# A change to a kernel

A Trainium2 kernel in raw Bass. Each change is traced through the code before it is run; then its result is given, and at the end why.

## The inputs

The reference program's inputs, by name, type and shape:

~~~text
dense_ctx: float32 [1024, 16]
ids: int32 [1024, 32]
tbl_0: float32 [1250, 64]
tbl_1: float32 [12500, 64]
tbl_2: float32 [12500, 64]
tbl_3: float32 [125000, 64]
tbl_4: float32 [125000, 64]
tbl_5: float32 [12500, 64]
tbl_6: float32 [125000, 64]
tbl_7: float32 [1250, 64]
tbl_8: float32 [1000, 64]
tbl_9: float32 [12500, 64]
tbl_10: float32 [1000, 64]
tbl_11: float32 [12500, 64]
tbl_12: float32 [1250, 64]
tbl_13: float32 [1000, 64]
tbl_14: float32 [12500, 64]
tbl_15: float32 [1250, 64]
tbl_16: float32 [1000, 64]
tbl_17: float32 [12500, 64]
tbl_18: float32 [1000, 64]
tbl_19: float32 [1250, 64]
tbl_20: float32 [1250, 64]
tbl_21: float32 [1000, 64]
tbl_22: float32 [1000, 64]
tbl_23: float32 [12500, 64]
tbl_24: float32 [1000, 64]
tbl_25: float32 [1250, 64]
tbl_26: float32 [1250, 64]
tbl_27: float32 [1250, 64]
tbl_28: float32 [1000, 64]
tbl_29: float32 [1000, 64]
tbl_30: float32 [1000, 64]
tbl_31: float32 [1000, 64]
W_top1: float32 [208, 512]
b_top1: float32 [512]
W_top2: float32 [512, 256]
b_top2: float32 [256]
W_top3: float32 [256, 1]
L0_rec_W1: float32 [128, 1024]
L0_rec_b1: float32 [128]
L0_rec_W2: float32 [128, 2048]
L0_rec_b2: float32 [128]
~~~

## The kernel

This version passes the check below.

~~~python
import concourse.bass as bass
from concourse import mybir
from contextlib import ExitStack
B = 1024
F = 32
D = 64
O = 128
H = 64
DENSE = 16
HID1, HID2 = 512, 256
P = 128
CB = 8
N = CB * D
CHUNKS = B // CB
PAIRS = CHUNKS // 2
BT = B // P
GS = P // F
PAIR_GATHERS = 2 * CB // GS
WRAP = F + F // 2
ROW = B * D
SH = P // F
K1 = (F // 2) // SH
HALF = F // 2
GH, GM = 16, 8
NI, NJ = H // GH, F // GM
PLAIN, SPLIT = (0, 2), (1, 3)
SPLIT_J = (NJ, NJ - 1)
REM = 2 * HALF
def build_dlrm(nc, a):
    fp32 = mybir.dt.float32
    fp32r = mybir.dt.float32r
    i32 = mybir.dt.int32
    ALU = mybir.AluOpType
    ACT = mybir.ActivationFunctionType
    ctx = ExitStack()
    with ctx:
        def sb(name, shape, dt=fp32):
            return ctx.enter_context(nc.sbuf_tensor(name, shape, dt))
        def ps(name, shape):
            return ctx.enter_context(nc.psum_tensor(name, shape, fp32))
        def sem(name):
            return ctx.enter_context(nc.semaphore(name))
        emb = nc.dram_tensor("emb_rows", [WRAP, ROW], fp32, kind="Internal")
        ids_n = sb("ids_n", [PAIRS, GS, PAIR_GATHERS, F], i32)
        ids_f = sb("ids_f", [PAIRS, PAIR_GATHERS, F * GS])
        table_row = sb("table_row", [P, 1])
        idx_all = sb("idx_all", [P, PAIR_GATHERS, PAIRS], i32)
        idx = sb("idx", [P, PAIR_GATHERS], i32)
        gathered = sb("gathered", [P, PAIR_GATHERS, D])
        w1T = sb("w1T", [P, K1, O])
        w1remT = [sb(f"w1remT_{s}", [3 * REM, O], fp32r) for s in range(2)]
        w2T = sb("w2T", [P, len(PLAIN) * NJ, O])
        w2full = sb("w2full", [P, O])
        w2hi = sb("w2hi", [P, len(SPLIT) * NJ, O], fp32r)
        w2lo = sb("w2lo", [P, len(SPLIT) * NJ, O], fp32r)
        w16hi = sb("w16hi", [P, HALF], fp32r)
        bias1 = sb("bias1", [P, 1])
        bias2 = sb("bias2", [P, 1])
        ident = sb("ident", [P, P])
        h0 = [sb(f"h0_{s}", [P, N]) for s in range(2)]
        h0shift = [sb(f"h0shift_{s}", [P, K1, N]) for s in range(2)]
        rem_a = sb("rem_a", [REM, N])
        rem_b = sb("rem_b", [REM, N])
        rem_prod = sb("rem_prod", [REM, N])
        rem_parts = sb("rem_parts", [3 * REM, N], fp32r)
        prod1 = [sb(f"prod1_{s}", [P, K1, N]) for s in range(2)]
        x1 = [sb(f"x1_{s}", [P, N]) for s in range(2)]
        x1rep = [sb(f"x1rep_{s}", [P, NI, N]) for s in range(2)]
        h0rep = [sb(f"h0rep_{s}", [P, NJ, N]) for s in range(2)]
        prod2 = [sb(f"prod2_{n}", [P, NJ, N]) for n in range(len(PLAIN))]
        prod2s = [sb(f"prod2s_{n}", [P, NJ, N]) for n in range(len(SPLIT))]
        prod2hi = [sb(f"prod2hi_{n}", [P, NJ, N], fp32r) for n in range(len(SPLIT))]
        prod2lo = [sb(f"prod2lo_{n}", [P, NJ, N], fp32r) for n in range(len(SPLIT))]
        z1 = sb("z1", [P, B])
        z2 = sb("z2", [P, B])
        dense_n = sb("dense_n", [P, BT, DENSE])
        denseT = sb("denseT", [DENSE, B])
        wt1a = sb("wt1a", [P, HID1])
        wt1b = sb("wt1b", [P, HID1])
        wt1c = sb("wt1c", [DENSE, HID1])
        wt2 = sb("wt2", [P, HID1 // P, HID2])
        wt3 = sb("wt3", [P, HID2 // P])
        bt1 = sb("bt1", [P, HID1 // P])
        bt2 = sb("bt2", [P, HID2 // P])
        hid1 = sb("hid1", [P, HID1 // P, N])
        hid2 = sb("hid2", [P, HID2 // P, N])
        y = sb("y", [1, B])
        acc1 = [ps(f"acc1_{s}", [P, N]) for s in range(2)]
        acc2 = [ps(f"acc2_{s}", [P, N]) for s in range(2)]
        tp = [ps(f"tp_{s}", [P, N]) for s in range(2)]
        weights_in = sem("weights_in")
        ids_in = sem("ids_in")
        ids_float = sem("ids_float")
        ids_turned = sem("ids_turned")
        idx_all_ready = sem("idx_all_ready")
        idx_ready = sem("idx_ready")
        lookups_begun = sem("lookups_begun")
        rows_gathered = sem("rows_gathered")
        emb_stored = sem("emb_stored")
        ident_zero = sem("ident_zero")
        ident_ready = sem("ident_ready")
        weights_grouped = sem("weights_grouped")
        weight_step = sem("weight_step")
        tp_filled = sem("tp_filled")
        tp_copied = sem("tp_copied")
        h0_in = [sem(f"h0_in_{s}") for s in range(2)]
        h0rep_in = [sem(f"h0rep_in_{s}") for s in range(2)]
        x1rep_in = [sem(f"x1rep_in_{s}") for s in range(2)]
        rem_in = sem("rem_in")
        rem_prod_ready = sem("rem_prod_ready")
        rem_hi_ready = sem("rem_hi_ready")
        prod1_ready = sem("prod1_ready")
        plain_ready = sem("plain_ready")
        split_ready = sem("split_ready")
        hi_ready = sem("hi_ready")
        lo_ready = sem("lo_ready")
        plain_used = sem("plain_used")
        split_used = sem("split_used")
        acc1_ready = sem("acc1_ready")
        x1_ready = sem("x1_ready")
        z2_ready = sem("z2_ready")
        hid1_mm = sem("hid1_mm")
        hid1_ready = sem("hid1_ready")
        hid2_mm = sem("hid2_mm")
        hid2_ready = sem("hid2_ready")
        y_mm = sem("y_mm")
        y_ready = sem("y_ready")
        y_stored = sem("y_stored")
        WEIGHT_DMAS = 12
        STORES = 16 * 2
        w1n = x1rep[0][:, 0:2, :].rearrange("o a n -> o (a n)")
        w2n = x1rep[1][:, :, :].rearrange("o a n -> o (a n)")
        w1fold = x1rep[0][:, 2, :]
        w16 = x1rep[0][:, 3, 0:HALF]
        w1rem = [x1rep[0][:, 3, P * (s + 1):P * (s + 1) + 3 * REM] for s in range(2)]
        w2r = prod2[0][:, :, :].rearrange("o i (j hm) -> o i j hm", j=NJ)
        transposes = [(w1fold[:, k * P:(k + 1) * P], P, w1T[:, k, :], None) for k in range(K1)]
        transposes += [(w1rem[s], 3 * REM, w1remT[s][:, :], None) for s in range(2)]
        for n, i in enumerate(PLAIN):
            transposes += [(w2r[:, i, j, :], P, w2T[:, NJ * n + j, :], None) for j in range(NJ)]
        for n, i in enumerate(SPLIT):
            transposes += [(w2r[:, i, j, :], P, w2hi[:, NJ * n + j, :], w2lo[:, NJ * n + j, :])
                           for j in range(SPLIT_J[n])]
        transposes += [(w2r[:, SPLIT[-1], NJ - 1, :], P, w2full[:, :], None)]
        transposes += [(dense_n[:, t, :], DENSE, denseT[:, t * P:(t + 1) * P], None) for t in range(BT)]
        def software_pipeline(eng, step):
            step(0, 0, 0, True, False)
            step(1, 0, 1, True, False)
            with eng.Fori(1, PAIRS - 1) as pair:
                step(2 * pair, pair, 0, False, False)
                step(2 * pair + 1, pair, 1, False, False)
            step(CHUNKS - 2, PAIRS - 1, 0, False, True)
            step(CHUNKS - 1, PAIRS - 1, 1, False, True)
        block = ctx.enter_context(nc.Block())
        @block.gpsimd
        def _(pool):
            nc.gpsimd.memset(ident[:, :], 0.0).then_inc(ident_zero, 1)
            pool.wait_ge(ident_zero, 1)
            nc.gpsimd.affine_select(out=ident[:, :], in_=ident[:, :], compare_op=ALU.not_equal, fill=1.0,
                                    base=0, pattern=[[-1, P]], channel_multiplier=1).then_inc(ident_ready, 1)
            pool.wait_ge(idx_all_ready, 1)
            with pool.Fori(0, PAIRS) as pair:
                nc.gpsimd.tensor_copy(idx[:, :].unsqueeze(2), idx_all[:, :, bass.ds(pair, 1)]).then_inc(idx_ready, 1)
                pool.wait_ge(idx_ready, pair + 1)
                pool.sem_inc(lookups_begun, 1)
                for g in range(PAIR_GATHERS):
                    nc.gpsimd.indirect_dma_start(
                        out=gathered[:, g, :], out_offset=None, in_=a["tables"],
                        in_offset=bass.IndirectOffsetOnAxis(ap=idx[:, g:g + 1], axis=0)).then_inc(rows_gathered, 16)
                pool.wait_ge(rows_gathered, 16 * PAIR_GATHERS * pair + 16 * PAIR_GATHERS)
                at = pair * (2 * N)
                for f0, nf in ((0, F), (F, WRAP - F)):
                    dst = bass.AP(emb, f0 * ROW + at, [[ROW, nf], [PAIR_GATHERS * D, GS], [1, PAIR_GATHERS * D]])
                    pool.dma_start(dst, gathered[0:nf * GS, :, :]).then_inc(emb_stored, 16)
                pool.wait_ge(emb_stored, STORES * pair + STORES)
        @block.sync
        def _(sp):
            sp.dma_start(ids_n[:, :, :, :], a["ids"].rearrange("(r q g) f -> r q g f", q=GS, g=PAIR_GATHERS)
                         ).then_inc(ids_in, 16)
            sp.dma_start(table_row[:, :], a["table_rows"]).then_inc(ids_in, 16)
            sp.dma_start(w1n, a["L0_rec_W1"]).then_inc(weights_in, 16)
            sp.dma_start(w2n, a["L0_rec_W2"]).then_inc(weights_in, 16)
            sp.dma_start(bias1[:, :], a["L0_rec_b1"].rearrange("(p one) -> p one", one=1)).then_inc(weights_in, 16)
            sp.dma_start(bias2[:, :], a["L0_rec_b2"].rearrange("(p one) -> p one", one=1)).then_inc(weights_in, 16)
            sp.dma_start(dense_n[:, :, :], a["dense_ctx"].rearrange("(t p) c -> p t c", p=P)).then_inc(weights_in, 16)
            sp.dma_start(wt1a[H:P, :], a["W_top1"][0:O - H, :]).then_inc(weights_in, 16)
            sp.dma_start(wt1b[:, :], a["W_top1"][O - H:2 * O - H, :]).then_inc(weights_in, 16)
            sp.dma_start(wt1c[:, :], a["W_top1"][2 * O - H:2 * O - H + DENSE, :]).then_inc(weights_in, 16)
            sp.dma_start(wt2[:, :, :], a["W_top2"].rearrange("(k p) n -> p k n", p=P)).then_inc(weights_in, 16)
            with nc.allow_non_contiguous_dma(reason="short columns of biases"):
                sp.dma_start(wt3[:, :], a["W_top3"].rearrange("(k p) one -> p (k one)", p=P)).then_inc(weights_in, 16)
                sp.dma_start(bt1[:, :], a["b_top1"].rearrange("(k p) -> p k", p=P)).then_inc(weights_in, 16)
                sp.dma_start(bt2[:, :], a["b_top2"].rearrange("(k p) -> p k", p=P)).then_inc(weights_in, 16)
            def load_h0(col, s):
                sp.dma_start(h0[s][:, :], bass.AP(emb, col, [[0, SH], [ROW, F], [1, N]])).then_inc(h0_in[s], 16)
                for k in range(K1):
                    src = bass.AP(emb, SH * k * ROW + col, [[ROW, SH], [ROW, F], [1, N]])
                    sp.dma_start(h0shift[s][:, k, :], src).then_inc(h0_in[s], 16)
            def load_rem(col):
                for t, f0 in ((rem_a, 0), (rem_b, HALF)):
                    src = bass.AP(emb, f0 * ROW + col, [[N, 2], [ROW, HALF], [1, N]])
                    sp.dma_start(t[:, :], src).then_inc(rem_in, 16)
            def load_h0rep(col, s):
                for j in range(NJ):
                    src = bass.AP(emb, GM * j * ROW + col, [[0, GH], [ROW, GM], [1, N]])
                    sp.dma_start(h0rep[s][:, j, :], src).then_inc(h0rep_in[s], 16)
            def replicate_x1(s):
                for i in range(NI):
                    src = x1[s][GH * i:GH * (i + 1), :].unsqueeze(1).to_broadcast([GH, GM, N])
                    sp.dma_start(x1rep[s][:, i, :], src).then_inc(x1rep_in[s], 16)
            sp.wait_ge(emb_stored, STORES)
            load_rem(0)
            load_h0(0, 0)
            load_h0(N, 1)
            load_h0rep(0, 0)
            load_h0rep(N, 1)
            sp.wait_ge(x1_ready, 1)
            replicate_x1(0)
            def step(c, pair, s, first, last):
                if not last and s == 0:
                    sp.wait_ge(emb_stored, STORES * pair + 2 * STORES)
                if first and s == 0:
                    sp.wait_ge(prod1_ready, 1)
                else:
                    sp.wait_ge(plain_ready, len(PLAIN) * c)
                if not last:
                    load_h0((c + 2) * N, s)
                    if s == 0:
                        load_rem((c + 2) * N)
                if not (last and s == 1):
                    sp.wait_ge(x1_ready, c + 2)
                    replicate_x1(1 - s)
                if not last:
                    sp.wait_ge(plain_ready, len(PLAIN) * c + len(PLAIN))
                    load_h0rep((c + 2) * N, s)
            software_pipeline(sp, step)
            sp.wait_ge(y_ready, 2)
            sp.dma_start(a["out"].rearrange("b one -> one b"), y[:, :]).then_inc(y_stored, 16)
            sp.wait_ge(y_stored, 16)
        @block.vector
        def _(dve):
            dve.wait_ge(ids_in, 32)
            nc.vector.tensor_copy(ids_f[:, :, :].rearrange("r g (f q) -> r g f q", q=GS),
                                  ids_n[:, :, :, :].rearrange("r q g f -> r g f q")).then_inc(ids_float, 1)
            dve.wait_ge(ids_turned, 1)
            nc.vector.tensor_scalar(idx_all[:, :, :], tp[0][:, 0:PAIR_GATHERS * PAIRS].rearrange(
                "p (g r) -> p g r", g=PAIR_GATHERS), table_row[:, :], None, ALU.add).then_inc(idx_all_ready, 1)
            dve.wait_ge(weights_in, 16 * WEIGHT_DMAS)
            for s in range(K1 * SH):
                for i0, n in ((0, F - s), (F - s, s)):
                    if n == 0:
                        continue
                    m0 = (i0 + s) % F
                    ij, ji = i0 * F + m0, m0 * F + i0
                    dst = w1fold[:, s * F + i0:s * F + i0 + n]
                    x = w1n[:, ij:ij + (n - 1) * (F + 1) + 1:F + 1]
                    if s == 0:
                        nc.vector.tensor_copy(dst, x)
                    else:
                        nc.vector.tensor_tensor(dst, x, w1n[:, ji:ji + (n - 1) * (F + 1) + 1:F + 1], ALU.add)
            ij, ji = HALF, HALF * F
            nc.vector.tensor_tensor(w16, w1n[:, ij:ij + (HALF - 1) * (F + 1) + 1:F + 1],
                                    w1n[:, ji:ji + (HALF - 1) * (F + 1) + 1:F + 1], ALU.add).then_inc(weight_step, 1)
            for s in range(2):
                last = nc.vector.memset(w1rem[s], 0.0)
            last.then_inc(weight_step, 1)
            dve.wait_ge(weight_step, 2)
            nc.vector.tensor_copy(w16hi[:, :], w16).then_inc(weight_step, 1)
            dve.wait_ge(weight_step, 3)
            for u in range(2):
                c0 = HALF * u
                nc.vector.tensor_copy(w1rem[u][:, c0:c0 + HALF], w16hi[:, :].bitcast(fp32))
                nc.vector.tensor_tensor(w1rem[u][:, REM + c0:REM + c0 + HALF], w16, w16hi[:, :].bitcast(fp32),
                                        ALU.subtract)
                nc.vector.tensor_copy(w1rem[u][:, 2 * REM + c0:2 * REM + c0 + HALF], w16hi[:, :].bitcast(fp32))
            for i in range(NI):
                for j in range(NJ):
                    src = w2n.rearrange("o (i hh jm) -> o i hh jm", i=NI, hh=GH)[:, i, :, GM * j:GM * (j + 1)]
                    last = nc.vector.tensor_copy(w2r[:, i, j, :].rearrange("o (hh mm) -> o hh mm", hh=GH), src)
            last.then_inc(weights_grouped, 1)
            parts = 0
            for n, (_, rows, dst, lo) in enumerate(transposes):
                dve.wait_ge(tp_filled, n + 1)
                src = tp[n % 2][0:rows, 0:P]
                if lo is None:
                    nc.vector.tensor_copy(dst, src).then_inc(tp_copied, 1)
                else:
                    parts += 1
                    nc.vector.tensor_copy(dst, src).then_inc(weight_step, 1)
                    dve.wait_ge(weight_step, 3 + parts)
                    nc.vector.tensor_tensor(lo, src, dst.bitcast(fp32), ALU.subtract).then_inc(tp_copied, 1)
            def remainder_products(pair):
                dve.wait_ge(rem_in, 32 * pair + 32)
                nc.vector.tensor_tensor(rem_prod[:, :], rem_a[:, :], rem_b[:, :], ALU.mult).then_inc(rem_prod_ready, 1)
            def products1(pair, s):
                dve.wait_ge(h0_in[s], 16 * (K1 + 1) * pair + 16 * (K1 + 1))
                return nc.vector.tensor_tensor(prod1[s][:, :, :], h0shift[s][:, :, :],
                                               h0[s][:, :].unsqueeze(1).to_broadcast([P, K1, N]), ALU.mult)
            def remainder_lo(pair):
                dve.wait_ge(rem_hi_ready, pair + 1)
                return nc.vector.tensor_tensor(rem_parts[2 * REM:3 * REM, :], rem_prod[:, :],
                                               rem_parts[0:REM, :].bitcast(fp32), ALU.subtract)
            remainder_products(0)
            products1(0, 0)
            remainder_lo(0).then_inc(prod1_ready, 1)
            def step(c, pair, s, first, last):
                if not last and s == 1:
                    dve.wait_ge(acc1_ready, c + 1)
                    remainder_products(pair + 1)
                    products1(pair + 1, 0)
                    remainder_lo(pair + 1).then_inc(prod1_ready, 1)
                elif s == 0:
                    if not first:
                        dve.wait_ge(acc1_ready, c)
                    products1(pair, 1).then_inc(prod1_ready, 1)
                dve.wait_ge(h0rep_in[s], 16 * NJ * pair + 16 * NJ)
                dve.wait_ge(x1rep_in[s], 16 * NI * pair + 16 * NI)
                def products2(dst, i):
                    return nc.vector.tensor_tensor(dst[:, :, :], h0rep[s][:, :, :],
                                                   x1rep[s][:, i, :].unsqueeze(1).to_broadcast([P, NJ, N]), ALU.mult)
                for n in range(2):
                    if not (first and s == 0):
                        dve.wait_ge(split_used, 2 * c + (n - 1))
                    products2(prod2s[n], SPLIT[n]).then_inc(split_ready, 1)
                    if not (first and s == 0):
                        dve.wait_ge(plain_used, 2 * c + (n - 1))
                    products2(prod2[n], PLAIN[n]).then_inc(plain_ready, 1)
                    dve.wait_ge(hi_ready, 2 * c + (n + 1))
                    m = SPLIT_J[n]
                    nc.vector.tensor_tensor(prod2lo[n][:, 0:m, :], prod2s[n][:, 0:m, :], prod2hi[n][:, 0:m, :].bitcast(fp32),
                                            ALU.subtract).then_inc(lo_ready, 1)
            software_pipeline(dve, step)
        @block.tensor
        def _(pe):
            pe.wait_ge(ident_ready, 1)
            pe.wait_ge(ids_float, 1)
            for g in range(PAIR_GATHERS):
                mm = nc.tensor.transpose(tp[0][:, g * PAIRS:(g + 1) * PAIRS], ids_f[:, g, :],
                                         ident[0:PAIRS, 0:PAIRS])
            mm.then_inc(ids_turned, 1)
            pe.wait_ge(idx_all_ready, 1)
            pe.wait_ge(weights_in, 16 * WEIGHT_DMAS)
            pe.wait_ge(weights_grouped, 1)
            for n, (src, rows, _, _) in enumerate(transposes):
                if n >= 2:
                    pe.wait_ge(tp_copied, n - 1)
                nc.tensor.transpose(tp[n % 2][0:rows, 0:P], src, ident[:, :]).then_inc(tp_filled, 1)
            pe.wait_ge(tp_copied, len(transposes))
            def layer1(s):
                for k in range(K1):
                    nc.tensor.matmul(acc1[s][:, :], w1T[:, k, :], prod1[s][:, k, :], start=(k == 0), stop=False)
                nc.tensor.matmul(acc1[s][:, :], w1remT[s][:, :], rem_parts[:, :],
                                 start=False, stop=True).then_inc(acc1_ready, 1)
            pe.wait_ge(prod1_ready, 1)
            layer1(0)
            def step(c, pair, s, first, last):
                if not (last and s == 1):
                    pe.wait_ge(prod1_ready, c + 2)
                    if not (first and s == 0):
                        pe.wait_ge(x1_ready, c)
                    layer1(1 - s)
                if not first:
                    pe.wait_ge(z2_ready, c - 1)
                for n in range(2):
                    pe.wait_ge(plain_ready, 2 * c + (n + 1))
                    for j in range(NJ):
                        mm = nc.tensor.matmul(acc2[s][:, :], w2T[:, NJ * n + j, :], prod2[n][:, j, :],
                                              start=(n == 0 and j == 0), stop=False)
                    mm.then_inc(plain_used, 1)
                    pe.wait_ge(lo_ready, 2 * c + (n + 1))
                    for j in range(NJ):
                        k = NJ * n + j
                        if j >= SPLIT_J[n]:
                            mm = nc.tensor.matmul(acc2[s][:, :], w2full[:, :], prod2s[n][:, j, :], start=False, stop=True)
                            continue
                        nc.tensor.matmul(acc2[s][:, :], w2lo[:, k, :], prod2hi[n][:, j, :], start=False, stop=False)
                        nc.tensor.matmul(acc2[s][:, :], w2hi[:, k, :], prod2lo[n][:, j, :], start=False, stop=False)
                        mm = nc.tensor.matmul(acc2[s][:, :], w2hi[:, k, :], prod2hi[n][:, j, :],
                                              start=False, stop=False)
                    mm.then_inc(split_used, 1)
            software_pipeline(pe, step)
            pe.wait_ge(x1_ready, CHUNKS)
            pe.wait_ge(z2_ready, CHUNKS)
            for half in range(2):
                cols = slice(half * N, (half + 1) * N)
                for m in range(HID1 // P):
                    n = half * (HID1 // P) + m
                    mc = slice(m * P, (m + 1) * P)
                    if n >= 2:
                        pe.wait_ge(hid1_ready, n - 1)
                    nc.tensor.matmul(acc1[m % 2][:, :], wt1b[:, mc], z2[:, cols], start=True, stop=False)
                    nc.tensor.matmul(acc1[m % 2][:, :], wt1a[H:P, mc], z1[H:P, cols], start=False, stop=False)
                    nc.tensor.matmul(acc1[m % 2][:, :], wt1c[:, mc], denseT[:, cols], start=False,
                                     stop=True).then_inc(hid1_mm, 1)
                pe.wait_ge(hid1_ready, (half + 1) * (HID1 // P))
                for m in range(HID2 // P):
                    if half:
                        pe.wait_ge(hid2_ready, half * (HID2 // P))
                    for k in range(HID1 // P):
                        mm = nc.tensor.matmul(acc2[m % 2][:, :], wt2[:, k, m * P:(m + 1) * P], hid1[:, k, :],
                                              start=(k == 0), stop=(k == HID1 // P - 1))
                    mm.then_inc(hid2_mm, 1)
                pe.wait_ge(hid2_ready, (half + 1) * (HID2 // P))
                for k in range(HID2 // P):
                    mm = nc.tensor.matmul(tp[half][0:1, :], wt3[:, k:k + 1], hid2[:, k, :],
                                          start=(k == 0), stop=(k == HID2 // P - 1))
                mm.then_inc(y_mm, 1)
        @block.scalar
        def _(act):
            def reduce_relu(acc, bias, out, z, c, ready):
                for b in range(CB):
                    cols = slice(b * D, (b + 1) * D)
                    ins = nc.scalar.activation(out[:, cols], acc[:, cols], ACT.Relu, bias=bias[:, :],
                                               accum_out=z[:, bass.ds(c * CB + b, 1)])
                ins.then_inc(ready, 1)
            def remainder_hi(pair):
                act.wait_ge(rem_prod_ready, pair + 1)
                nc.scalar.copy(rem_parts[0:REM, :], rem_prod[:, :])
                nc.scalar.copy(rem_parts[REM:2 * REM, :], rem_prod[:, :]).then_inc(rem_hi_ready, 1)
            act.wait_ge(weights_in, 16 * WEIGHT_DMAS)
            remainder_hi(0)
            act.wait_ge(acc1_ready, 1)
            reduce_relu(acc1[0], bias1, x1[0], z1, 0, x1_ready)
            def step(c, pair, s, first, last):
                def product_hi(n):
                    act.wait_ge(split_ready, 2 * c + (n + 1))
                    if not (first and s == 0):
                        act.wait_ge(split_used, 2 * c + (n - 1))
                    m = SPLIT_J[n]
                    nc.scalar.copy(prod2hi[n][:, 0:m, :], prod2s[n][:, 0:m, :]).then_inc(hi_ready, 1)
                if not last and s == 1:
                    remainder_hi(pair + 1)
                product_hi(0)
                if not (first and s == 0):
                    act.wait_ge(split_used, 2 * c)
                    reduce_relu(acc2[1 - s], bias2, acc2[1 - s], z2, c - 1, z2_ready)
                if not (last and s == 1):
                    act.wait_ge(acc1_ready, c + 2)
                    if not (first and s == 0):
                        act.wait_ge(x1rep_in[1 - s], 16 * NI * (pair + s))
                    reduce_relu(acc1[1 - s], bias1, x1[1 - s], z1, c + 1, x1_ready)
                product_hi(1)
            software_pipeline(act, step)
            act.wait_ge(split_used, 2 * CHUNKS)
            reduce_relu(acc2[1], bias2, acc2[1], z2, CHUNKS - 1, z2_ready)
            for half in range(2):
                for m in range(HID1 // P):
                    n = half * (HID1 // P) + m
                    act.wait_ge(hid1_mm, n + 1)
                    if half and m == 0:
                        act.wait_ge(hid2_mm, HID2 // P)
                    nc.scalar.activation(hid1[:, m, :], acc1[m % 2][:, :], ACT.Relu,
                                         bias=bt1[:, m:m + 1]).then_inc(hid1_ready, 1)
                for m in range(HID2 // P):
                    act.wait_ge(hid2_mm, half * (HID2 // P) + m + 1)
                    if half and m == 0:
                        act.wait_ge(y_mm, 1)
                    nc.scalar.activation(hid2[:, m, :], acc2[m % 2][:, :], ACT.Relu,
                                         bias=bt2[:, m:m + 1]).then_inc(hid2_ready, 1)
                act.wait_ge(y_mm, half + 1)
                nc.scalar.copy(y[0:1, half * N:(half + 1) * N], tp[half][0:1, :]).then_inc(y_ready, 1)
def kernel(**inputs):
    import numpy as _np
    import concourse.bacc as _bacc
    from concourse import mybir as _mybir
    from concourse.bass_utils import run_bass_kernel_spmd as _run
    nc = _bacc.Bacc("TRN2", target_bir_lowering=False, num_devices=1)
    tables = [_np.asarray(inputs.pop(f"tbl_{f}")) for f in range(F)]
    first_row = _np.cumsum([0] + [t.shape[0] for t in tables[:-1]])
    inputs["tables"] = _np.concatenate(tables, axis=0)
    inputs["table_rows"] = _np.repeat(first_row.astype(_np.float32), GS)[:, None]
    arrays, aps = {}, {}
    for name, value in inputs.items():
        v = _np.ascontiguousarray(value)
        arrays[f"in_{name}"] = v
        aps[name] = nc.dram_tensor(f"in_{name}", v.shape, _mybir.dt.from_np(v.dtype), kind="ExternalInput").ap()
    aps["out"] = nc.dram_tensor("out_y", (B, 1), _mybir.dt.float32, kind="ExternalOutput").ap()
    build_dlrm(nc, aps)
    r = _run(nc, [arrays], core_ids=[0])
    return r.results[0]["out_y"]
~~~

## The check

Each version is built for the chip and then run in the instruction-level simulator with its race detector on. The run must end, and the outputs must be finite and agree with the reference within bounds. A version can fail by a data race, a semaphore race, a deadlock, NaN or inf, wrong values, a read of memory that it has not written, or a refusal by the build. The simulator fills memory that was never written with NaN and refuses most reads of bytes that still belong to an earlier tile.

## Change 1, to the kernel above

~~~diff
--- before.py
+++ after.py
@@ -8,6 +8,7 @@
 H = 64
 DENSE = 16
 HID1, HID2 = 512, 256
+M1, M2 = HID1 // 128, HID2 // 128
 P = 128
 CB = 8
 N = CB * D
@@ -48,7 +49,7 @@
         idx = sb("idx", [P, PAIR_GATHERS], i32)
         gathered = sb("gathered", [P, PAIR_GATHERS, D])
         w1T = sb("w1T", [P, K1, O])
-        w1remT = [sb(f"w1remT_{s}", [3 * REM, O], fp32r) for s in range(2)]
+        w1remT = sb("w1remT", [3 * REM, 2, O], fp32r)
         w2T = sb("w2T", [P, len(PLAIN) * NJ, O])
         w2full = sb("w2full", [P, O])
         w2hi = sb("w2hi", [P, len(SPLIT) * NJ, O], fp32r)
@@ -77,17 +78,18 @@
         denseT = sb("denseT", [DENSE, B])
         wt1a = sb("wt1a", [P, HID1])
         wt1b = sb("wt1b", [P, HID1])
-        wt1c = sb("wt1c", [DENSE, HID1])
         wt2 = sb("wt2", [P, HID1 // P, HID2])
         wt3 = sb("wt3", [P, HID2 // P])
         bt1 = sb("bt1", [P, HID1 // P])
         bt2 = sb("bt2", [P, HID2 // P])
-        hid1 = sb("hid1", [P, HID1 // P, N])
-        hid2 = sb("hid2", [P, HID2 // P, N])
+        hid1 = [prod2[h] for h in range(2)]
+        hid2 = [prod1[h] for h in range(2)]
         y = sb("y", [1, B])
         acc1 = [ps(f"acc1_{s}", [P, N]) for s in range(2)]
         acc2 = [ps(f"acc2_{s}", [P, N]) for s in range(2)]
         tp = [ps(f"tp_{s}", [P, N]) for s in range(2)]
+        top_acc = [acc1[0], acc1[1], tp[0], tp[1]]
+        w1_in = sem("w1_in")
         weights_in = sem("weights_in")
         ids_in = sem("ids_in")
         ids_float = sem("ids_float")
@@ -97,9 +99,11 @@
         lookups_begun = sem("lookups_begun")
         rows_gathered = sem("rows_gathered")
         emb_stored = sem("emb_stored")
+        wt1a_zero = sem("wt1a_zero")
         ident_zero = sem("ident_zero")
         ident_ready = sem("ident_ready")
-        weights_grouped = sem("weights_grouped")
+        w1_folded = sem("w1_folded")
+        w2_grouped = sem("w2_grouped")
         weight_step = sem("weight_step")
         tp_filled = sem("tp_filled")
         tp_copied = sem("tp_copied")
@@ -119,14 +123,13 @@
         acc1_ready = sem("acc1_ready")
         x1_ready = sem("x1_ready")
         z2_ready = sem("z2_ready")
-        hid1_mm = sem("hid1_mm")
-        hid1_ready = sem("hid1_ready")
-        hid2_mm = sem("hid2_mm")
-        hid2_ready = sem("hid2_ready")
+        dense_placed = sem("dense_placed")
+        top_mm = sem("top_mm")
+        top_ready = sem("top_ready")
         y_mm = sem("y_mm")
         y_ready = sem("y_ready")
         y_stored = sem("y_stored")
-        WEIGHT_DMAS = 12
+        WEIGHT_DMAS = 11
         STORES = 16 * 2
         w1n = x1rep[0][:, 0:2, :].rearrange("o a n -> o (a n)")
         w2n = x1rep[1][:, :, :].rearrange("o a n -> o (a n)")
@@ -134,15 +137,20 @@
         w16 = x1rep[0][:, 3, 0:HALF]
         w1rem = [x1rep[0][:, 3, P * (s + 1):P * (s + 1) + 3 * REM] for s in range(2)]
         w2r = prod2[0][:, :, :].rearrange("o i (j hm) -> o i j hm", j=NJ)
-        transposes = [(w1fold[:, k * P:(k + 1) * P], P, w1T[:, k, :], None) for k in range(K1)]
-        transposes += [(w1rem[s], 3 * REM, w1remT[s][:, :], None) for s in range(2)]
-        for n, i in enumerate(PLAIN):
-            transposes += [(w2r[:, i, j, :], P, w2T[:, NJ * n + j, :], None) for j in range(NJ)]
+        def four(t):
+            return t.rearrange("p k o -> p (k o)")
+        turns1 = [([w1fold[:, k * P:(k + 1) * P] for k in range(K1)], P, [(0, K1 * P, four(w1T[:, :, :]), None)]),
+                  (w1rem, 3 * REM, [(0, 2 * P, four(w1remT[:, :, :]), None)])]
+        turns2 = [([w2r[:, i, j, :] for j in range(NJ)], P,
+                   [(0, NJ * P, four(w2T[:, NJ * n:NJ * (n + 1), :]), None)]) for n, i in enumerate(PLAIN)]
         for n, i in enumerate(SPLIT):
-            transposes += [(w2r[:, i, j, :], P, w2hi[:, NJ * n + j, :], w2lo[:, NJ * n + j, :])
-                           for j in range(SPLIT_J[n])]
-        transposes += [(w2r[:, SPLIT[-1], NJ - 1, :], P, w2full[:, :], None)]
-        transposes += [(dense_n[:, t, :], DENSE, denseT[:, t * P:(t + 1) * P], None) for t in range(BT)]
+            m, k = SPLIT_J[n], NJ * n
+            parts = [(0, m * P, four(w2hi[:, k:k + m, :]), four(w2lo[:, k:k + m, :]))]
+            if m < NJ:
+                parts.append((m * P, NJ * P, w2full[:, :], None))
+            turns2.append(([w2r[:, i, j, :] for j in range(NJ)], P, parts))
+        turns2 += [([dense_n[:, 4 * h + t, :] for t in range(4)], DENSE,
+                    [(0, N, denseT[:, h * N:(h + 1) * N], None)]) for h in range(2)]
         def software_pipeline(eng, step):
             step(0, 0, 0, True, False)
             step(1, 0, 1, True, False)
@@ -154,6 +162,7 @@
         block = ctx.enter_context(nc.Block())
         @block.gpsimd
         def _(pool):
+            nc.gpsimd.memset(wt1a[0:H, :], 0.0).then_inc(wt1a_zero, 1)
             nc.gpsimd.memset(ident[:, :], 0.0).then_inc(ident_zero, 1)
             pool.wait_ge(ident_zero, 1)
             nc.gpsimd.affine_select(out=ident[:, :], in_=ident[:, :], compare_op=ALU.not_equal, fill=1.0,
@@ -178,14 +187,15 @@
             sp.dma_start(ids_n[:, :, :, :], a["ids"].rearrange("(r q g) f -> r q g f", q=GS, g=PAIR_GATHERS)
                          ).then_inc(ids_in, 16)
             sp.dma_start(table_row[:, :], a["table_rows"]).then_inc(ids_in, 16)
-            sp.dma_start(w1n, a["L0_rec_W1"]).then_inc(weights_in, 16)
+            sp.dma_start(w1n, a["L0_rec_W1"]).then_inc(w1_in, 16)
             sp.dma_start(w2n, a["L0_rec_W2"]).then_inc(weights_in, 16)
             sp.dma_start(bias1[:, :], a["L0_rec_b1"].rearrange("(p one) -> p one", one=1)).then_inc(weights_in, 16)
             sp.dma_start(bias2[:, :], a["L0_rec_b2"].rearrange("(p one) -> p one", one=1)).then_inc(weights_in, 16)
             sp.dma_start(dense_n[:, :, :], a["dense_ctx"].rearrange("(t p) c -> p t c", p=P)).then_inc(weights_in, 16)
             sp.dma_start(wt1a[H:P, :], a["W_top1"][0:O - H, :]).then_inc(weights_in, 16)
             sp.dma_start(wt1b[:, :], a["W_top1"][O - H:2 * O - H, :]).then_inc(weights_in, 16)
-            sp.dma_start(wt1c[:, :], a["W_top1"][2 * O - H:2 * O - H + DENSE, :]).then_inc(weights_in, 16)
+            sp.wait_ge(wt1a_zero, 1)
+            sp.dma_start(wt1a[0:DENSE, :], a["W_top1"][2 * O - H:2 * O - H + DENSE, :]).then_inc(weights_in, 16)
             sp.dma_start(wt2[:, :, :], a["W_top2"].rearrange("(k p) n -> p k n", p=P)).then_inc(weights_in, 16)
             with nc.allow_non_contiguous_dma(reason="short columns of biases"):
                 sp.dma_start(wt3[:, :], a["W_top3"].rearrange("(k p) one -> p (k one)", p=P)).then_inc(weights_in, 16)
@@ -245,7 +255,7 @@
             dve.wait_ge(ids_turned, 1)
             nc.vector.tensor_scalar(idx_all[:, :, :], tp[0][:, 0:PAIR_GATHERS * PAIRS].rearrange(
                 "p (g r) -> p g r", g=PAIR_GATHERS), table_row[:, :], None, ALU.add).then_inc(idx_all_ready, 1)
-            dve.wait_ge(weights_in, 16 * WEIGHT_DMAS)
+            dve.wait_ge(w1_in, 16)
             for s in range(K1 * SH):
                 for i0, n in ((0, F - s), (F - s, s)):
                     if n == 0:
@@ -272,23 +282,22 @@
                 nc.vector.tensor_copy(w1rem[u][:, c0:c0 + HALF], w16hi[:, :].bitcast(fp32))
                 nc.vector.tensor_tensor(w1rem[u][:, REM + c0:REM + c0 + HALF], w16, w16hi[:, :].bitcast(fp32),
                                         ALU.subtract)
-                nc.vector.tensor_copy(w1rem[u][:, 2 * REM + c0:2 * REM + c0 + HALF], w16hi[:, :].bitcast(fp32))
-            for i in range(NI):
-                for j in range(NJ):
-                    src = w2n.rearrange("o (i hh jm) -> o i hh jm", i=NI, hh=GH)[:, i, :, GM * j:GM * (j + 1)]
-                    last = nc.vector.tensor_copy(w2r[:, i, j, :].rearrange("o (hh mm) -> o hh mm", hh=GH), src)
-            last.then_inc(weights_grouped, 1)
-            parts = 0
-            for n, (_, rows, dst, lo) in enumerate(transposes):
-                dve.wait_ge(tp_filled, n + 1)
-                src = tp[n % 2][0:rows, 0:P]
-                if lo is None:
-                    nc.vector.tensor_copy(dst, src).then_inc(tp_copied, 1)
-                else:
-                    parts += 1
-                    nc.vector.tensor_copy(dst, src).then_inc(weight_step, 1)
-                    dve.wait_ge(weight_step, 3 + parts)
-                    nc.vector.tensor_tensor(lo, src, dst.bitcast(fp32), ALU.subtract).then_inc(tp_copied, 1)
+                last = nc.vector.tensor_copy(w1rem[u][:, 2 * REM + c0:2 * REM + c0 + HALF], w16hi[:, :].bitcast(fp32))
+            last.then_inc(w1_folded, 1)
+            def store_turned(turns, n0):
+                parts = 0
+                for n, (_, rows, places) in enumerate(turns, n0):
+                    dve.wait_ge(tp_filled, n + 1)
+                    for c0, c1, dst, lo in places:
+                        src = tp[n % 2][0:rows, c0:c1]
+                        last = nc.vector.tensor_copy(dst, src)
+                        if lo is not None:
+                            parts += 1
+                            last.then_inc(weight_step, 1)
+                            dve.wait_ge(weight_step, 3 + parts)
+                            last = nc.vector.tensor_tensor(lo, src, dst.bitcast(fp32), ALU.subtract)
+                    last.then_inc(tp_copied, 1)
+            store_turned(turns1, 0)
             def remainder_products(pair):
                 dve.wait_ge(rem_in, 32 * pair + 32)
                 nc.vector.tensor_tensor(rem_prod[:, :], rem_a[:, :], rem_b[:, :], ALU.mult).then_inc(rem_prod_ready, 1)
@@ -303,6 +312,12 @@
             remainder_products(0)
             products1(0, 0)
             remainder_lo(0).then_inc(prod1_ready, 1)
+            dve.wait_ge(weights_in, 16 * WEIGHT_DMAS)
+            for i in range(NI):
+                src = w2n.rearrange("o (i hh j mm) -> o i j hh mm", i=NI, hh=GH, j=NJ)[:, i]
+                last = nc.vector.tensor_copy(w2r[:, i].rearrange("o j (hh mm) -> o j hh mm", hh=GH), src)
+            last.then_inc(w2_grouped, 1)
+            store_turned(turns2, len(turns1))
             def step(c, pair, s, first, last):
                 if not last and s == 1:
                     dve.wait_ge(acc1_ready, c + 1)
@@ -330,6 +345,10 @@
                     nc.vector.tensor_tensor(prod2lo[n][:, 0:m, :], prod2s[n][:, 0:m, :], prod2hi[n][:, 0:m, :].bitcast(fp32),
                                             ALU.subtract).then_inc(lo_ready, 1)
             software_pipeline(dve, step)
+            dve.wait_ge(x1_ready, CHUNKS)
+            nc.vector.memset(z1[0:H, :], 0.0).then_inc(weight_step, 1)
+            dve.wait_ge(weight_step, 3 + len(SPLIT) + 1)
+            nc.vector.tensor_copy(z1[0:DENSE, :], denseT[:, :]).then_inc(dense_placed, 1)
         @block.tensor
         def _(pe):
             pe.wait_ge(ident_ready, 1)
@@ -339,20 +358,26 @@
                                          ident[0:PAIRS, 0:PAIRS])
             mm.then_inc(ids_turned, 1)
             pe.wait_ge(idx_all_ready, 1)
-            pe.wait_ge(weights_in, 16 * WEIGHT_DMAS)
-            pe.wait_ge(weights_grouped, 1)
-            for n, (src, rows, _, _) in enumerate(transposes):
-                if n >= 2:
-                    pe.wait_ge(tp_copied, n - 1)
-                nc.tensor.transpose(tp[n % 2][0:rows, 0:P], src, ident[:, :]).then_inc(tp_filled, 1)
-            pe.wait_ge(tp_copied, len(transposes))
+            def turn(turns, n0):
+                for n, (sources, rows, _) in enumerate(turns, n0):
+                    if n >= 2:
+                        pe.wait_ge(tp_copied, n - 1)
+                    for k, src in enumerate(sources):
+                        mm = nc.tensor.transpose(tp[n % 2][0:rows, k * P:(k + 1) * P], src, ident[:, :])
+                    mm.then_inc(tp_filled, 1)
+            pe.wait_ge(w1_folded, 1)
+            turn(turns1, 0)
+            pe.wait_ge(tp_copied, len(turns1))
             def layer1(s):
                 for k in range(K1):
                     nc.tensor.matmul(acc1[s][:, :], w1T[:, k, :], prod1[s][:, k, :], start=(k == 0), stop=False)
-                nc.tensor.matmul(acc1[s][:, :], w1remT[s][:, :], rem_parts[:, :],
+                nc.tensor.matmul(acc1[s][:, :], w1remT[:, s, :], rem_parts[:, :],
                                  start=False, stop=True).then_inc(acc1_ready, 1)
             pe.wait_ge(prod1_ready, 1)
             layer1(0)
+            pe.wait_ge(w2_grouped, 1)
+            turn(turns2, len(turns1))
+            pe.wait_ge(tp_copied, len(turns1) + len(turns2))
             def step(c, pair, s, first, last):
                 if not (last and s == 1):
                     pe.wait_ge(prod1_ready, c + 2)
@@ -367,43 +392,45 @@
                         mm = nc.tensor.matmul(acc2[s][:, :], w2T[:, NJ * n + j, :], prod2[n][:, j, :],
                                               start=(n == 0 and j == 0), stop=False)
                     mm.then_inc(plain_used, 1)
+                    m = SPLIT_J[n]
+                    pe.wait_ge(hi_ready, 2 * c + (n + 1))
+                    for j in range(m):
+                        k = NJ * n + j
+                        nc.tensor.matmul(acc2[s][:, :], w2lo[:, k, :], prod2hi[n][:, j, :], start=False, stop=False)
+                        nc.tensor.matmul(acc2[s][:, :], w2hi[:, k, :], prod2hi[n][:, j, :], start=False, stop=False)
+                    if m < NJ:
+                        nc.tensor.matmul(acc2[s][:, :], w2full[:, :], prod2s[n][:, m, :], start=False, stop=False)
                     pe.wait_ge(lo_ready, 2 * c + (n + 1))
-                    for j in range(NJ):
+                    for j in range(m):
                         k = NJ * n + j
-                        if j >= SPLIT_J[n]:
-                            mm = nc.tensor.matmul(acc2[s][:, :], w2full[:, :], prod2s[n][:, j, :], start=False, stop=True)
-                            continue
-                        nc.tensor.matmul(acc2[s][:, :], w2lo[:, k, :], prod2hi[n][:, j, :], start=False, stop=False)
-                        nc.tensor.matmul(acc2[s][:, :], w2hi[:, k, :], prod2lo[n][:, j, :], start=False, stop=False)
-                        mm = nc.tensor.matmul(acc2[s][:, :], w2hi[:, k, :], prod2hi[n][:, j, :],
-                                              start=False, stop=False)
+                        mm = nc.tensor.matmul(acc2[s][:, :], w2hi[:, k, :], prod2lo[n][:, j, :],
+                                              start=False, stop=(n == 1 and j == m - 1))
                     mm.then_inc(split_used, 1)
             software_pipeline(pe, step)
-            pe.wait_ge(x1_ready, CHUNKS)
-            pe.wait_ge(z2_ready, CHUNKS)
-            for half in range(2):
-                cols = slice(half * N, (half + 1) * N)
-                for m in range(HID1 // P):
-                    n = half * (HID1 // P) + m
-                    mc = slice(m * P, (m + 1) * P)
-                    if n >= 2:
-                        pe.wait_ge(hid1_ready, n - 1)
-                    nc.tensor.matmul(acc1[m % 2][:, :], wt1b[:, mc], z2[:, cols], start=True, stop=False)
-                    nc.tensor.matmul(acc1[m % 2][:, :], wt1a[H:P, mc], z1[H:P, cols], start=False, stop=False)
-                    nc.tensor.matmul(acc1[m % 2][:, :], wt1c[:, mc], denseT[:, cols], start=False,
-                                     stop=True).then_inc(hid1_mm, 1)
-                pe.wait_ge(hid1_ready, (half + 1) * (HID1 // P))
-                for m in range(HID2 // P):
-                    if half:
-                        pe.wait_ge(hid2_ready, half * (HID2 // P))
-                    for k in range(HID1 // P):
-                        mm = nc.tensor.matmul(acc2[m % 2][:, :], wt2[:, k, m * P:(m + 1) * P], hid1[:, k, :],
-                                              start=(k == 0), stop=(k == HID1 // P - 1))
-                    mm.then_inc(hid2_mm, 1)
-                pe.wait_ge(hid2_ready, (half + 1) * (HID2 // P))
-                for k in range(HID2 // P):
-                    mm = nc.tensor.matmul(tp[half][0:1, :], wt3[:, k:k + 1], hid2[:, k, :],
-                                          start=(k == 0), stop=(k == HID2 // P - 1))
+            pe.wait_ge(dense_placed, 1)
+            for h in range(2):
+                cols = slice(h * N, (h + 1) * N)
+                pe.wait_ge(z2_ready, (h + 1) * CHUNKS // 2)
+                for m in range(M1):
+                    n, mc = h * M1 + m, slice(m * P, (m + 1) * P)
+                    if n >= len(top_acc):
+                        pe.wait_ge(top_ready, n - len(top_acc) + 1)
+                    acc = top_acc[n % len(top_acc)]
+                    nc.tensor.matmul(acc[:, :], wt1a[:, mc], z1[:, cols], start=True, stop=False)
+                    nc.tensor.matmul(acc[:, :], wt1b[:, mc], z2[:, cols], start=False, stop=True).then_inc(top_mm, 1)
+            for h in range(2):
+                for m in range(M2):
+                    n = 2 * M1 + h * M2 + m
+                    pe.wait_ge(top_ready, max((h + 1) * M1, n - len(top_acc) + 1))
+                    for k in range(M1):
+                        mm = nc.tensor.matmul(top_acc[n % len(top_acc)][:, :], wt2[:, k, m * P:(m + 1) * P],
+                                              hid1[h][:, k, :], start=(k == 0), stop=(k == M1 - 1))
+                    mm.then_inc(top_mm, 1)
+            for h in range(2):
+                pe.wait_ge(top_ready, 2 * M1 + (h + 1) * M2)
+                for k in range(M2):
+                    mm = nc.tensor.matmul(acc2[h][0:1, :], wt3[:, k:k + 1], hid2[h][:, k, :],
+                                          start=(k == 0), stop=(k == M2 - 1))
                 mm.then_inc(y_mm, 1)
         @block.scalar
         def _(act):
@@ -443,22 +470,16 @@
             software_pipeline(act, step)
             act.wait_ge(split_used, 2 * CHUNKS)
             reduce_relu(acc2[1], bias2, acc2[1], z2, CHUNKS - 1, z2_ready)
-            for half in range(2):
-                for m in range(HID1 // P):
-                    n = half * (HID1 // P) + m
-                    act.wait_ge(hid1_mm, n + 1)
-                    if half and m == 0:
-                        act.wait_ge(hid2_mm, HID2 // P)
-                    nc.scalar.activation(hid1[:, m, :], acc1[m % 2][:, :], ACT.Relu,
-                                         bias=bt1[:, m:m + 1]).then_inc(hid1_ready, 1)
-                for m in range(HID2 // P):
-                    act.wait_ge(hid2_mm, half * (HID2 // P) + m + 1)
-                    if half and m == 0:
-                        act.wait_ge(y_mm, 1)
-                    nc.scalar.activation(hid2[:, m, :], acc2[m % 2][:, :], ACT.Relu,
-                                         bias=bt2[:, m:m + 1]).then_inc(hid2_ready, 1)
-                act.wait_ge(y_mm, half + 1)
-                nc.scalar.copy(y[0:1, half * N:(half + 1) * N], tp[half][0:1, :]).then_inc(y_ready, 1)
+            for layer, (ms, bias, hid) in enumerate(((M1, bt1, hid1), (M2, bt2, hid2))):
+                for h in range(2):
+                    for m in range(ms):
+                        n = layer * 2 * M1 + h * ms + m
+                        act.wait_ge(top_mm, n + 1)
+                        nc.scalar.activation(hid[h][:, m, :], top_acc[n % len(top_acc)][:, :], ACT.Relu,
+                                             bias=bias[:, m:m + 1]).then_inc(top_ready, 1)
+            for h in range(2):
+                act.wait_ge(y_mm, h + 1)
+                nc.scalar.copy(y[0:1, h * N:(h + 1) * N], acc2[h][0:1, :]).then_inc(y_ready, 1)
 def kernel(**inputs):
     import numpy as _np
     import concourse.bacc as _bacc
~~~

### Trace

1. The diff, hunk by hunk.
- Constants: `M1, M2` = 4, 2.
- Buffers: `w1remT` becomes one [96, 2, 128] tensor. `wt1c`, `hid1` and `hid2` go. `hid1[h]` is now `prod2[h]`, `hid2[h]` is `prod1[h]`, and `top_acc` is `acc1[0], acc1[1], tp[0], tp[1]`.
- Semaphores: seven in (`w1_in`, `wt1a_zero`, `w1_folded`, `w2_grouped`, `dense_placed`, `top_mm`, `top_ready`), five out. `WEIGHT_DMAS` is 11.
- Transposes: grouped, up to four per `tp` bank, split into `turns1` and `turns2`.
- Pool: memset of `wt1a[0:H]`. SP: W1 signals `w1_in`; the dense weights go to `wt1a[0:DENSE]`.
- DVE: W1 first, then `prod1` of chunk 0, then the W2 grouping, `store_turned(turns2, ...)`, and `z1[0:H]` refilled at the end.
- PE: the same split, split products reordered around `hi_ready`, and a new top network. ACT: new top loops.

2. DMA counts. `weights_in` now comes from w2n, bias1, bias2, dense_n, wt1a[H:P], wt1b, wt1a[0:16], wt2, wt3, bt1, bt2, which is 11. DVE and ACT wait for 176, the full total. `w1_in` has one DMA and a wait of 16. No subset of increments can satisfy either wait.

3. `wt1a`. Pool zeroes rows 0-63 and raises `wt1a_zero`; SP waits for it and then loads rows 0-15 from W_top1 rows 192:208. The rows 64-127 DMA is on other partitions. PE no longer waits on `weights_in` directly; does it reach these bytes in order? DVE waits for 176, then raises `w2_grouped`, and PE has `pe.wait_ge(w2_grouped, 1)`. That chain also covers `dense_n`, `wt1b`, `wt2` and `wt3`.

4. First group of transposes. K1 = 16 // 4 = 4. Turn 0 writes `tp[0]` columns 0:512, exactly 2 KiB; turn 1 writes `tp[1][0:96, 0:256]`. `w1rem` sources are columns 128:224 and 256:352 of `x1rep[0][:, 3]`. Can one transpose damage its neighbour in the bank? The Trainium skill's PSUM page says that the first-matmul flag clears bits and not data, and calls four 128×128 transposes in a bank fine because nothing accumulates. `tp[0]` held the turned ids; `pe.wait_ge(idx_all_ready, 1)` closes that reuse.

5. Second group. The list is 2 plain, 2 split and 2 dense, so n = 2..7.
- PE at n=2 waits `tp_copied` 1, at n=3 waits 2, at n=7 waits 6: each time the previous copy out of that bank.
- Split n=0: hi and lo are 512 wide. Split n=1: 384 wide, slots 4:7 of `w2hi`, then `(384, 512, w2full)`.
- `weight_step` stands at 3; the hi copies bring it to 4 and 5, matching `3 + parts` inside the one `turns2` call.
- `tp_copied` sits on the last copy of the turn. The skill describes the DVE queue as strict FIFO, so the earlier reads of that bank are in front of the signalling one.
- Dense: h=0 takes t 0..3, h=1 takes 4..7, each into 512 columns of `denseT`, all eight tiles.

6. W2 grouping. Source `(i hh j mm)` with 4, 16, 4, 8 gives h*32+m, as before. Both sides of the copy are [128, 4, 16, 8]: three free dims, source steps 8, 32, 1. `[:, i]` leaves the trailing dims whole. The target is contiguous, so `w2r[:, i, j, hh*8+mm]` gets the same element as before.

7. Scratch held longer: is W2 overwritten by the early pipeline?
- `x1rep[1]` holds w2n until the grouping. Its first overwrite is `replicate_x1(1)` after `x1_ready` 2. ACT reaches 2 only after `product_hi(0)`, which waits `split_ready` 1, raised by DVE after `store_turned(turns2, ...)`.
- `x1rep[0]` holds W1 scratch. `replicate_x1(0)` follows `x1_ready` 1, which follows `acc1_ready` 1, which follows `turns1` on PE and the DVE reads.
- `prod2[0]` holds `w2r`. DVE overwrites it in step 0 after waiting `tp_filled` 8, so PE's reads are over.
- `prod1[0]`, `h0` and `rem_*` share nothing with the scratch.

8. Startup cycle? DVE waits `rem_hi_ready` 1; ACT needs `weights_in` and `rem_prod_ready`. SP issues every weight DMA after `wt1a_zero`, Pool's first instruction. PE does `layer1(0)` and then waits for `w2_grouped`, which DVE reaches without PE. Then `tp_filled` and `tp_copied` alternate. No cycle appears.

9. Split products. At c=0, n=0 PE waits `hi_ready` 1 and reads `prod2hi[0]`; ACT wrote it after `split_ready` 1. At n=1 PE reads `prod2s[1]` through `w2full` before `lo_ready`; `hi_ready` 2 implies `split_ready` 2, so DVE wrote it. At c=64 the waits are 129 and 130, at c=127 they are 255 and 256. All three products stay, and `split_used` follows the last read of hi, lo and s. The group starts at n=0, j=0 and stops at n=1, j=2. Could waiting for `hi_ready` block? ACT's second `product_hi` waits behind `acc1_ready` c+2, which PE raised at the step's beginning, and `split_used` 2c, raised in the step before.

10. `z1` reuse. DVE waits `x1_ready` 128, so every ACT accumulator write to z1 is done; it memsets rows 0-63, raising `weight_step` to 6, and waits `3 + 2 + 1` = 6 before copying `denseT` into rows 0-15. This matters because the skill warns that same-engine order does not protect a dependent access. `denseT` completion is behind `tp_copied` 8, PE, and the x1 chain. Rows 16-63 are zero on both operands, so no NaN enters the 128-row contraction. `dense_placed` also carries z1[64:128] to PE.

11. Top layer 1. `(h + 1) * CHUNKS // 2` is 64 then 128; columns 0:512 are chunks 0..63. n=0..3 use four different banks, whose earlier readers ended with `x1_ready` 128 and `tp_copied` 8. n=4 waits `top_ready` 1 and n=7 waits 4, each the ACT read of the same bank. ACT starts this layer after the final `acc2[1]` reduction, which PE does not hold up.

12. Top layer 2. n=8, 9, 10, 11 wait for 5, 6, 8, 8. The bank reuse needs are 5, 6, 7, 8 and the `hid1` needs are 4, 4, 8, 8; all met. ACT's index gives 0..7 then 8..11, with `top_mm` n+1. `prod2[h]` has 4 slots for M1 = 4, `prod1[h]` has 4 for M2 = 2. Does ACT overwrite a live `prod1` or `prod2`? Its first write waits `top_mm` 1, on a PE matmul issued after all pipeline matmuls; the skill states that matmuls complete in program order. DVE's writes precede those reads.

13. Output. PE waits `top_ready` 10 and 12, writes `acc2[h][0:1]`, whose ACT reductions ended by `z2_ready` 128. ACT copies after `y_mm` 1 and 2, and SP stores after `y_ready` 2. SBUF shrinks, since `hid1`, `hid2` and `wt1c` are gone.

14. Weighing: no fault is left standing. The riskiest new access is the W2 scratch in `x1rep[1]` read after the pipeline has started; `act.wait_ge(split_ready, 2 * c + (n + 1))`, before ACT can raise `x1_ready` to 2, closes it. A small residue stays with builder handling of the partial index and merged views. The forecast is a pass.

Verdict before the run: it passes the check (chance of passing: 91 in 100).

### Result

The version passed the check.

## Why change 1 passed

A near version deadlocked:

~~~text
DeadlockException: Deadlock detected!
simulate(): machine quiescent with 18 timeline(s) still parked — deadlock:
  core 0 I-1321: parked on SemWait { wait: SyncWait { sync_type: semaphore, id: 138, ant_name: Some("top_mm"), wait_mode: sem_ge_imm, wait_value: Some(1), wait_reg: None }, receive_overhead_ns: 8 }
  core 0 I-1362: parked on SemWait { wait: SyncWait { sync_type: semaphore, id: 96, ant_name: Some("barrier_Pool_Activation_PE_DVE_SP_gather"), wait_mode: sem_ge_imm, wait_value: Some(4), wait_reg: None }, receive_overhead_ns: 8 }
[cut]
~~~

From that version to this one:

~~~diff
--- before.py
+++ after.py
@@ -348,5 +348,5 @@
             dve.wait_ge(x1_ready, CHUNKS)
             nc.vector.memset(z1[0:H, :], 0.0).then_inc(weight_step, 1)
-            dve.wait_ge(weight_step, 3 + len(SPLIT) + 2)
+            dve.wait_ge(weight_step, 3 + len(SPLIT) + 1)
             nc.vector.tensor_copy(z1[0:DENSE, :], denseT[:, :]).then_inc(dense_placed, 1)
         @block.tensor
~~~

The place that could most easily break is the hand count of `weight_step` at the tail. The code decides it: a `wait_ge` opens only if the increments reach its value.

The recount gives one from the `w16` add, one from the last `w1rem` memset and one from the `w16hi` copy, making 3. `store_turned(turns2, len(turns1))` adds one per grouped split turn, two in all, making 5. `memset(z1[0:H, :], 0.0)` makes 6. `dve.wait_ge(weight_step, 3 + len(SPLIT) + 1)` asks for exactly 6. That full count also places the memset's completion before the `denseT` copy to the same rows.

The near version asked for `3 + len(SPLIT) + 2`, which is 7, and no later increment exists. DVE stops there and never raises `dense_placed`. PE stays at `pe.wait_ge(dense_placed, 1)` before its first top matmul, so ACT stays at `act.wait_ge(top_mm, n + 1)` with n = 0. I-1321 shows that last link, parked on `top_mm` at 1. The DVE and PE waits are not in the printed part of the message, but the one differing line leads to them. The wait on the gather barrier at 4 is likely a consequence.

On a chip. No chip run of this version is shown, and a pass in the simulator leaves that open.

The trace in hindsight. Step 10 decided it: it counted `weight_step` to 6 against `3 + 2 + 1`, the very sum that the near version gets wrong. Step 5 supplied the 4 and 5 beneath it.

Step 8 is false in two places. "SP issues every weight DMA after `wt1a_zero`": only five of the 11 `weights_in` DMAs follow that wait (`wt1a[0:DENSE]`, `wt2`, `wt3`, `bt1`, `bt2`), and W1 also precedes it. "which DVE reaches without PE": DVE first needs `ids_turned` and `tp_filled` 1 and 2, all from PE, though these come before PE's `w2_grouped` wait. Absence of a cycle stands.

The pass settles step 14's doubt about the builder's handling of the partial index and merged views.

To carry over. When a change regroups the instructions that raise a shared running semaphore and adds a later wait on it, recount every increment up to that wait. Here seven split copies became two, and a target one too high stops DVE, then PE and ACT.
